# A change to a kernel

A Trainium2 kernel in Tile for eight cores. Each change is traced through the code before it is run; then its result is given, and at the end why.

## The inputs

From the reference program:

~~~python
kernel_name = 'mk_metaformer_d1_conv_nchw512_r4_4e329b'
~~~

The reference program's inputs, by name, type and shape, before any split over the cores:

~~~text
x: bfloat16 [4, 128, 32, 32]
L0_conv_w_scale1: bfloat16 [32, 128, 1, 1]
L0_conv_gn1_g: bfloat16 [32]
L0_conv_gn1_b: bfloat16 [32]
L0_conv_w_cata: bfloat16 [9, 32, 3, 3]
L0_conv_w_catb: bfloat16 [9, 32, 3, 3]
L0_conv_w_catc: bfloat16 [9, 32, 3, 3]
L0_conv_w_catd: bfloat16 [9, 32, 3, 3]
L0_conv_w_scale2: bfloat16 [32, 160, 1, 1]
L0_conv_gn2_g: bfloat16 [32]
L0_conv_gn2_b: bfloat16 [32]
L0_conv_w_scale3: bfloat16 [128, 32, 1, 1]
L0_conv_gn3_g: bfloat16 [128]
L0_conv_gn3_b: bfloat16 [128]
L0_ffn_gate_w: bfloat16 [8, 128]
L0_ffn_w1: bfloat16 [8, 512, 128]
L0_ffn_b1: bfloat16 [8, 512]
L0_ffn_w2: bfloat16 [8, 128, 512]
L0_ffn_b2: bfloat16 [8, 128]
~~~

## The kernel

This version passes the check below.

~~~python
import numpy as np
import ml_dtypes
import concourse.bass as bass
import concourse.tile as tile
from concourse import mybir
from concourse.libnrt import (
    PhysicalAddress,
    get_dma_mask_from_physical,
    logical_to_physical_core_id,
)
BF = mybir.dt.bfloat16
F32 = mybir.dt.float32
AF = mybir.ActivationFunctionType
OP = mybir.AluOpType
AX = mybir.AxisListType
DILS = (1, 4, 8, 12)
GROUPS = [list(range(8))]
def input_shard_spec():
    return {"x": (("core_a", "core_b"), None, None, None)}
def _bf(a):
    return np.ascontiguousarray(a).astype(ml_dtypes.bfloat16)
def _const_a():
    p = np.arange(128)
    return _bf(np.concatenate([np.eye(128), np.eye(128) - 1.0 / 128, np.full((128, 128), 1.0 / 128)], axis=1))
def _const_b():
    p = np.arange(128)
    g1 = (p[:, None] % 32 == p[None, :] % 32) / 1024.0
    g2 = (p[:, None] // 4 == p[None, :] // 4) / 8.0
    g3 = (p[:, None] // 4 == p[None, :] // 4) / 4.0
    segm = np.broadcast_to((np.arange(32) % 8 != 0) * 1.0, (128, 32))
    bm = (p[:, None] % 4 == np.arange(4)[None, :]) * 1.0
    return _bf(np.concatenate([g1, g2, g3, segm, bm], axis=1))
def _const_w():
    ewc = np.zeros((36, 4, 4, 4, 9))
    for d in range(4):
        for k in range(9):
            for b in range(4):
                ewc[9 * d + k, b, d, b, k] = 1.0
    ew2 = np.zeros((36, 4, 32, 4))
    for o in range(32):
        for b in range(4):
            ew2[o, b, o, b] = 1.0
    return _bf(np.concatenate([ewc.reshape(36, 576), ew2.reshape(36, 512)], axis=1))
def _const_m():
    q = np.eye(128).reshape(128, 4, 32)
    z = np.zeros((128, 32))
    return _bf(
        np.stack(
            [
                np.concatenate([q[:, 0], q[:, 1], z, z, q[:, 2], q[:, 3]], axis=1),
                np.concatenate([q[:, 2], q[:, 3], q[:, 0], q[:, 1], z, z], axis=1),
            ]
        )
    )
def _win(t, i, j, d):
    slot = 4 + (i - 1) * (4 if d == 1 else d // 4)
    c = 12 + (j - 1) * d
    return t[:, slot, c : c + 32, :].rearrange("p c r -> p (c r)")
def kernel(tc, ins, outs):
    nc = tc.nc
    with (
        tc.sbuf_pool(name="sb", bufs=1) as sb,
        tc.psum_pool(name="pwt", bufs=1) as pwt,
    ):
        gath = sb.tile([128, 4, 8, 128], BF, name="gath")
        yx = sb.tile([128, 130], F32, name="yx")
        with tc.collective(
            replica_groups=GROUPS, shared_outs=[gath[:], yx[:]], sems=5
        ) as cc:
            with tc.manual_schedule(
                engines={mybir.EngineType.PE, mybir.EngineType.Activation, mybir.EngineType.DVE}
            ):
                _body(tc, nc, ins, outs[0], sb, pwt, gath, yx, cc)
def _arms(tc):
    for arm in tc.SwitchCoreId([mybir.EngineType.Pool]):
        rank = arm.logical % 8
        base = arm.logical - rank
        def route(r):
            phys = logical_to_physical_core_id(base + r, arm.node_id_4)
            pa = PhysicalAddress.from_phys(phys)
            return pa.pnc, pa.rid, get_dma_mask_from_physical(arm.pa.phys, phys)
        def mask_between(r, s):
            a = logical_to_physical_core_id(base + r, arm.node_id_4)
            b = logical_to_physical_core_id(base + s, arm.node_id_4)
            return get_dma_mask_from_physical(a, b)
        yield rank, route, mask_between
def _body(tc, nc, ins, out, sb, pwt, gath, yx, cc):
    V, S, G, T = nc.vector, nc.scalar, nc.gpsimd, nc.tensor
    ca_d = nc.inline_tensor(_const_a(), name="kca")
    cb_d = nc.inline_tensor(_const_b(), name="kcb")
    cw_d = nc.inline_tensor(_const_w(), name="kcw")
    cm_d = nc.inline_tensor(_const_m(), name="kcm")
    x0 = ins["x"][0]
    xw = sb.tile([128, 2, 512], BF, name="xw")
    xo = sb.tile([128, 512], BF, name="xo")
    ca = sb.tile([128, 384], BF, name="ca")
    cb = sb.tile([128, 384 + 36], BF, name="cb")
    cw = sb.tile([36, 1088], BF, name="cw")
    mk = sb.tile([128, 192], BF, name="mk")
    w1c = sb.tile([32, 128], BF, name="w1c")
    wc = sb.tile([36, 288], BF, name="wc")
    w2c = sb.tile([32, 160], BF, name="w2c")
    w3c = sb.tile([128, 32], BF, name="w3c")
    prm = sb.tile([128, 6], BF, name="prm")
    w1s = sb.tile([128, 8, 4, 128], BF, name="w1s")
    w2s = sb.tile([128, 8, 512], BF, name="w2s")
    gw = sb.tile([8, 128], BF, name="gw")
    b2s = sb.tile([8, 128], BF, name="b2s")
    b1s = sb.tile([128, 8, 4], BF, name="b1s")
    xdw = sb.tile([128, 9, 56, 4], BF, name="xdw")
    tb = sb.tile([128, 512], BF, name="tb")
    eps = sb.tile([128, 2], F32, name="eps")
    eps2 = sb.tile([128, 2], F32, name="eps2")
    wz = sb.tile([128, 1], BF, name="wz")
    V.memset(wz[:], 0.0)
    for s in range(2):
        nc.sync.dma_start(
            out=xw[:, s, :].rearrange("p (r c) -> p r c", r=16), in_=x0[:, 16 * s : 16 * s + 16, :]
        )
    S.dma_start(out=ca[:], in_=ca_d[:, :])
    S.dma_start(out=w1c[:], in_=ins["L0_conv_w_scale1"][:, :, 0, 0])
    S.dma_start(out=cb[:], in_=cb_d[:, :])
    S.dma_start(out=cw[:], in_=cw_d[:, :])
    S.preload_act_table_set("natural_log_exp_and_others")
    pid = nc.sync.partition_id()
    half = nc.sync.snap(pid % 2)
    for q, n in enumerate("abcd"):
        nc.sync.dma_start(
            out=wc[9 * q : 9 * q + 9, :],
            in_=ins["L0_conv_w_cat" + n][:, :, :, :].rearrange("k c i j -> k (c i j)"),
        )
    nc.sync.dma_start(out=w2c[:], in_=ins["L0_conv_w_scale2"][:, :, 0, 0])
    nc.sync.dma_start(out=mk[:], in_=cm_d[bass.ds(half, 1), :, :].rearrange("a p i -> (a p) i"))
    for q, n in enumerate(("gn1_g", "gn1_b", "gn2_g", "gn2_b")):
        src = ins["L0_conv_" + n][:]
        G.dma_start(
            out=prm[:, q : q + 1],
            in_=bass.AP(src.tensor, src.offset, [[0, 4], [1, 32], [1, 1]] if q < 2 else [[1, 32], [0, 4], [1, 1]]),
        )
    for q, n in enumerate(("gn3_g", "gn3_b")):
        G.dma_start(out=prm[:, 4 + q : 5 + q], in_=ins["L0_conv_" + n][:].unsqueeze(1))
    for hh in range(2):
        e0 = 4 * hh
        nc.sync.dma_start(
            out=w2s[:, e0 : e0 + 4], in_=ins["L0_ffn_w2"][e0 : e0 + 4].rearrange("e d h -> d e h")
        )
    for hh in range(2):
        e0 = 4 * hh
        nc.sync.dma_start(
            out=w1s[:, e0 : e0 + 4],
            in_=ins["L0_ffn_w1"][e0 : e0 + 4].rearrange("e (p j) d -> p e j d", j=4),
        )
    G.dma_start(out=b1s[:], in_=ins["L0_ffn_b1"][:, :].rearrange("e (p j) -> p e j", j=4))
    G.dma_start(out=gw[:], in_=ins["L0_ffn_gate_w"][:, :])
    G.dma_start(out=w3c[:], in_=ins["L0_conv_w_scale3"][:, :, 0, 0])
    G.dma_start(out=b2s[:], in_=ins["L0_ffn_b2"][:, :])
    nc.sync.dma_start(
        out=xo[:].rearrange("p (r c) -> p r c", r=16), in_=x0[:, bass.ds(half * 16, 16), :]
    )
    V.memset(eps[:, 0:1], 1e-6)
    V.memset(eps[:, 1:2], 1e-5)
    V.memset(eps2[:, 0:1], 0.0)
    V.memset(eps2[:, 1:2], 1e-5)
    V.memset(xdw[:, :, 0:12, :], 0.0)
    V.memset(xdw[:, :, 44:56, :], 0.0)
    V.memset(tb[96:128, :], 1.0)
    ident = ca[:, 0:128]
    center = ca[:, 128:256]
    ones = ca[:, 256:384]
    segm = cb[:, 384:416]
    bm = cb[:, 416:420]
    ewc = cw[:, 0:576].rearrange("p (b n) -> p b n", b=4)
    ew2 = cw[:, 576:1088].rearrange("p (b n) -> p b n", b=4)
    gs = sb.tile([128, 3, 128], F32, name="gs")
    prf = sb.tile([128, 6], F32, name="prf")
    G.tensor_copy(prf[:], prm[:])
    w1m = sb.tile([128, 8, 4, 128], BF, name="w1m")
    gn = sb.tile([8, 128], BF, name="gn")
    w3r = sb.tile([128, 32, 4], BF, name="w3r")
    for e in range(8):
        G.tensor_sub(
            w1m[:, e, :, 0:127], w1s[:, e, :, 0:127], w1s[:, e, :, 127:128].to_broadcast([128, 4, 127])
        )
        G.tensor_copy(w1m[:, e, :, 127:128], b1s[:, e, :].unsqueeze(2))
        if e == 0:
            G.tensor_scalar(gn[:], gw[:, 127:128].to_broadcast([8, 128]), -1.0, 0.0, OP.mult, OP.add)
            G.tensor_copy(w3r[:], w3c[:].unsqueeze(2).to_broadcast([128, 32, 4]))
    w1t = sb.tile([128, 32], BF, name="w1t")
    w1h = sb.tile([128, 32], BF, name="w1h")
    w1l = sb.tile([128, 32], BF, name="w1l")
    wcd = sb.tile([128, 9, 144], BF, name="wcd")
    w2b = sb.tile([128, 5, 128], BF, name="w2b")
    w3t = sb.tile([128, 4, 128], BF, name="w3t")
    gwt = sb.tile([128, 8], BF, name="gwt")
    w1T = sb.tile([128, 8, 4, 128], BF, name="w1T")
    w2T = sb.tile([128, 8, 4, 128], BF, name="w2T")
    todo = [(1, e) for e in range(8)] + [(0, e) for e in range(8)]
    def copy(eng, o, i):
        (V.tensor_copy if eng == "V" else S.copy)(o, i)
    def fill(engs):
        for eng in engs:
            if not todo:
                return
            which, e = todo.pop(0)
            wq = pp.tile([128, 4, 128], BF, name="wq", tag="wt", bufs=2)
            for j in range(4):
                src = w2s[:, e, :].rearrange("p (h j) -> p h j", j=4)[:, :, j] if which else w1m[:, e, j, :]
                T.transpose(wq[:, j, :], src, ident)
            copy(eng, (w2T if which else w1T)[:, e], wq[:])
    def prep_wc(g, eng):
        wq = pp.tile([128, 512], F32, name="wq", tag="wt", bufs=2)
        for u in range(3):
            tap = 3 * g + u
            a = wc[:, tap : tap + 1]
            lt = bass.AP(a.tensor, a.offset, [list(a.ap[0]), [9, 32]])
            for b in range(4):
                T.matmul(
                    wq[32 * b : 32 * b + 32, 144 * u : 144 * u + 144],
                    lhsT=lt,
                    rhs=ewc[0:36, b, :],
                    start=True,
                    stop=True,
                    tile_position=(0, 32 * b),
                )
        copy(eng, wcd[:, 3 * g : 3 * g + 3, :].rearrange("p t n -> p (t n)"), wq[:, 0:432])
    def prep_w2(qs, eng):
        wq = pp.tile([128, 512], F32, name="wq", tag="wt", bufs=2)
        for u, q in enumerate(qs):
            for b in range(4):
                T.matmul(
                    wq[32 * b : 32 * b + 32, 128 * u : 128 * u + 128],
                    lhsT=w2c[:, 32 * q : 32 * q + 32],
                    rhs=ew2[0:32, b, :],
                    start=True,
                    stop=True,
                    tile_position=(0, 32 * b),
                )
        n = len(qs)
        copy(eng, w2b[:, qs[0] : qs[0] + n, :].rearrange("p q n -> p (q n)"), wq[:, 0 : 128 * n])
    def prep_w3(eng):
        wq = pp.tile([128, 512], F32, name="wq", tag="wt", bufs=2)
        T.matmul(
            wq[:, 0:128], lhsT=w3r[:].rearrange("p o b -> p (o b)"), rhs=ident, start=True, stop=True
        )
        T.matmul(wq[:, 128:136], lhsT=gw[:], rhs=ca[0:8, 0:8], start=True, stop=False)
        T.matmul(
            wq[:, 128:136], lhsT=gn[:], rhs=ca[0:8, 0:8], start=False, stop=True
        )
        V.tensor_mul(
            w3t[:],
            wq[:, 0:128].unsqueeze(1).to_broadcast([128, 4, 128]),
            bm.unsqueeze(2).to_broadcast([128, 4, 128]),
        )
        copy(eng, gwt[:], wq[:, 128:136])
    def rms(out, g, b, gp):
        gv = out[:, 3:5]
        V.tensor_add(gv, gp[:], eps2[:])
        V.scalar_tensor_tensor(out[:, 2:3], gv[:, 0:1], gv[:, 0:1], gv[:, 1:2], OP.mult, OP.subtract, reverse1=True)
        S.activation(out[:, 2:3], out[:, 2:3], AF.Ln)
        S.activation(out[:, 2:3], out[:, 2:3], AF.Exp, scale=-0.5)
        V.tensor_mul(out[:, 0:1], out[:, 2:3], g)
        V.scalar_tensor_tensor(out[:, 1:2], gv[:, 0:1], out[:, 0:1], b, OP.mult, OP.subtract, reverse1=True)
    ysb = sb.tile([128, 130], F32, name="ysb")
    x1 = sb.tile([128, 512], F32, name="x1")
    x1b = sb.tile([128, 512], BF, name="x1b")
    with tc.psum_pool(name="pp", bufs=1) as pp:
        def bank(shape, name, dt=F32):
            return pp.tile(shape, dt, name=name, tag="b", bufs=5)
        wp = bank([128, 512], "wp")
        def warm(n):
            for _ in range(n):
                T.matmul(
                    wp[:],
                    lhsT=wz[:].to_broadcast([128, 128]),
                    rhs=wz[:].to_broadcast([128, 512]),
                    start=True,
                    stop=True,
                )
        warm(6)
        xc = [bank([128, 512], "xc%d" % s) for s in range(2)]
        for s in range(2):
            T.matmul(xc[s][:], lhsT=center, rhs=xw[:, s, :], start=True, stop=True)
        p1 = pp.tile([128, 2, 32], F32, name="p1", tag="wt", bufs=2)
        T.matmul(p1[:, 0, :], lhsT=w1c[:], rhs=ca[0:32, 0:32], start=True, stop=True)
        V.tensor_copy(w1t[:], p1[:, 0, :])
        T.matmul(p1[:, 1, :], lhsT=center, rhs=w1t[:], start=True, stop=True)
        V.tensor_copy(w1h[:], p1[:, 1, :])
        V.tensor_sub(w1l[:], p1[:, 1, :], w1h[:])
        V.tensor_copy(gs[:].rearrange("p a c -> p (a c)"), cb[:, 0:384])
        sq = sb.tile([128, 2, 512], BF, name="sq")
        zr = bank([128, 256], "zr")
        var = bank([128, 256], "var")
        S.activation(sq[:, 0, :], xc[0][:], AF.Square)
        S.activation(sq[:, 1, :], xc[1][:], AF.Square)
        for q in range(4):
            for u, w in enumerate((w1h, w1l)):
                T.matmul(
                    zr[32 * q : 32 * q + 32, :],
                    lhsT=w[:],
                    rhs=xw[:, q // 2, 256 * (q % 2) : 256 * (q % 2) + 256],
                    start=u == 0,
                    stop=u == 1,
                    tile_position=(0, 32 * q),
                )
        for q in range(4):
            T.matmul(
                var[32 * q : 32 * q + 32, :],
                lhsT=ones[:, 0:32],
                rhs=sq[:, q // 2, 256 * (q % 2) : 256 * (q % 2) + 256],
                start=True,
                stop=True,
                tile_position=(0, 32 * q),
            )
        rstd = sb.tile([128, 256], F32, name="rstd")
        S.activation(rstd[:], var[:], AF.Ln, bias=eps[:, 0:1])
        S.activation(rstd[:], rstd[:], AF.Exp, scale=-0.5)
        warm(3)
        zs = sb.tile([128, 256], F32, name="zs")
        st1 = sb.tile([128, 2], F32, name="st1")
        ab1 = sb.tile([128, 5], F32, name="ab1")
        V.tensor_tensor_reduce(zs[:], zr[:], rstd[:], 1.0, 0.0, OP.mult, OP.add, accum_out=st1[:, 0:1])
        prep_wc(0, "V")
        prep_wc(1, "V")
        zq = sb.tile([128, 256], F32, name="zq")
        S.activation(zq[:], zs[:], AF.Square, accum_out=st1[:, 1:2])
        gp1 = pwt.tile([128, 2], F32, name="gp1", tag="sm")
        T.matmul(gp1[:], lhsT=gs[:, 0, :], rhs=st1[:], start=True, stop=True)
        prep_wc(2, "S")
        rms(ab1, prf[:, 0:1], prf[:, 1:2], gp1)
        xd = sb.tile([128, 256], BF, name="xd")
        S.activation(xd[:], zs[:], AF.Relu, bias=ab1[:, 1:2], scale=ab1[:, 0:1])
        prep_w2([0, 1, 2], "V")
        prep_w2([3, 4], "V")
        zw = [bank([128, 512], "zw%d" % s) for s in range(2)]
        cuts = []
        for b in range(4):
            i = 0
            while i < 28:
                rho = 4 * b - 12 + i
                if rho < 0:
                    q, r, l = 2 + (16 + rho) // 8, (16 + rho) % 8, mk[:, 64 + 32 * ((16 + rho) // 8) :]
                elif rho < 16:
                    q, r, l = rho // 8, rho % 8, mk[:, 32 * (rho // 8) :]
                else:
                    q, r, l = 2 + (rho - 16) // 8, (rho - 16) % 8, mk[:, 128 + 32 * ((rho - 16) // 8) :]
                n = min(8 - r, 28 - i)
                if i < 16:
                    n = min(n, 16 - i)
                cuts.append((b, i, n, q, r, l))
                i += n
        cuts.sort(key=lambda c: (c[1], c[0]))
        for b, i, n, q, r, l in cuts:
            T.matmul(
                zw[i // 16][32 * b : 32 * b + 32, (i % 16) * 32 : (i % 16 + n) * 32],
                lhsT=l[:, 0:32],
                rhs=xd[:, 32 * r : 32 * (r + n)],
                start=True,
                stop=True,
                tile_position=(0, 32 * b),
            )
        def put(eng, slot, n, src):
            copy(eng, xdw[:, slot : slot + n, 12:44, :], src.rearrange("p (g r c) -> p g c r", g=n, c=32))
        put("S", 3, 2, zw[0][:, 256:512])
        put("V", 5, 1, zw[1][:, 0:128])
        put("S", 0, 1, zw[0][:, 352:480])
        copy("V", xdw[:, 8, 12:44, 0:3], zw[0][:, 416:512].rearrange("p (r c) -> p c r", c=32))
        copy("V", xdw[:, 8, 12:44, 3:4], zw[1][:, 0:32].rearrange("p (r c) -> p c r", c=32))
        put("S", 1, 2, zw[0][:, 0:256])
        put("V", 6, 2, zw[1][:, 128:384])
        lg = bank([128, 4, 36], "lg")
        Y = bank([128, 128], "Y")
        lgv = lg[:].rearrange("p d (b k) -> p (d b) k", b=4)
        mx = sb.tile([128, 16], F32, name="mx")
        ls = sb.tile([128, 16, 9], F32, name="ls")
        ex = sb.tile([128, 16, 9], F32, name="ex")
        sm = sb.tile([128, 16], F32, name="sm")
        rs = sb.tile([128, 16], F32, name="rs")
        E = sb.tile([128, 4, 9, 4], BF, name="E")
        Gs = sb.tile([128, 4, 9, 128], BF, name="Gs")
        P = sb.tile([128, 4, 9, 128], BF, name="P")
        order = [4, 1, 8, 12]
        widx = [1, 0, 2, 3]
        def logits(u):
            d, di = order[u], widx[u]
            for tap in range(9):
                i, j = divmod(tap, 3)
                T.matmul(
                    lg[:, u, :],
                    lhsT=_win(xdw, i, j, d),
                    rhs=wcd[:, tap, 36 * di : 36 * di + 36],
                    start=tap == 0,
                    stop=tap == 8,
                )
        gi = [0]
        def proj(u, i):
            d, di = order[u], widx[u]
            gi[0] += 1
            g = (
                bank([128, 3, 128], "g")
                if gi[0] % 5 in (1, 2, 3)
                else pp.tile([128, 3, 128], F32, name="gw", tag="wt", bufs=2)
            )
            for j in range(3):
                T.matmul(g[:, j, :], lhsT=_win(xdw, i, j, d), rhs=w2b[:, 1 + di, :], start=True, stop=True)
            return g
        def soft1(u0, n):
            r = slice(4 * u0, 4 * (u0 + n))
            V.tensor_reduce(mx[:, r], lgv[:, r], AX.X, OP.max)
            V.tensor_sub(ls[:, r], lgv[:, r], mx[:, r].unsqueeze(2).to_broadcast([128, 4 * n, 9]))
            S.activation(ex[:, r], ls[:, r], AF.Exp)
        def soft2(u0, n):
            r = slice(4 * u0, 4 * (u0 + n))
            V.tensor_reduce(sm[:, r], ex[:, r], AX.X, OP.add)
            V.reciprocal(rs[:, r], sm[:, r])
            V.tensor_mul(
                E[:, u0 : u0 + n].rearrange("p d k b -> p d b k"),
                ex[:, r].rearrange("p (d b) k -> p d b k", b=4),
                rs[:, r].rearrange("p (d b) -> p d b", b=4).unsqueeze(3).to_broadcast([128, n, 4, 9]),
            )
        def prod(u, k0, k1, src):
            V.tensor_mul(
                P[:, u, k0:k1].rearrange("p k (o b) -> p k o b", b=4),
                src.rearrange("p k (o b) -> p k o b", b=4),
                E[:, u, k0:k1].unsqueeze(2).to_broadcast([128, k1 - k0, 32, 4]),
            )
        def accum(u, last=False):
            for k in range(9):
                T.matmul(Y[:], lhsT=P[:, u, k, :], rhs=ident, start=False, stop=last and k == 8)
        def evac(u, i, g):
            S.copy(Gs[:, u, 3 * i : 3 * i + 3, :], g[:])
        logits(0)
        logits(1)
        soft1(0, 2)
        T.matmul(Y[:], lhsT=w2b[:, 0, :], rhs=_win(xdw, 1, 1, 1), start=True, stop=False)
        for i in range(3):
            evac(0, i, proj(0, i))
        logits(2)
        logits(3)
        soft2(0, 2)
        soft1(2, 2)
        prod(0, 0, 9, Gs[:, 0])
        for i in range(3):
            evac(1, i, proj(1, i))
        accum(0)
        soft2(2, 2)
        prod(1, 0, 9, Gs[:, 1])
        for i in range(3):
            evac(2, i, proj(2, i))
        accum(1)
        g = proj(3, 0)
        evac(3, 0, g)
        g1 = proj(3, 1)
        g2 = proj(3, 2)
        prod(2, 0, 9, Gs[:, 2])
        accum(2)
        prod(3, 3, 6, g1[:])
        prod(3, 6, 9, g2[:])
        prod(3, 0, 3, Gs[:, 3, 0:3])
        accum(3, last=True)
        sty = sb.tile([128, 6], F32, name="sty")
        S.copy(ysb[:, 0:128], Y[:])
        V.bn_stats(sty[:], Y[:])
        V.bn_aggr(ysb[:, 128:130], sty[:])
        V.scalar_tensor_tensor(
            ysb[:, 129:130], ysb[:, 128:129], ysb[:, 128:129], ysb[:, 129:130], OP.mult, OP.add
        )
        for rank, route, _ in _arms(tc):
            pnc, rid, mask = route(rank ^ 1)
            cc.remote_dma(
                yx[:], ysb[:], remote_sem=cc.sems[0], pid=pnc, routing_id=rid, dma_engine_mask=mask
            )
            cc.wait_inc(cc.sems[0], bin(mask).count("1"), acquire=[yx[:]])
        prep_w3("V")
        fill("VSVVSVVSVVSVVSVV")
        ab2 = sb.tile([128, 5], F32, name="ab2")
        gp2 = pwt.tile([128, 2], F32, name="gp2", tag="sm")
        T.matmul(gp2[:], lhsT=gs[:, 1, :], rhs=ysb[:, 128:130], start=True, stop=False)
        T.matmul(gp2[:], lhsT=gs[:, 1, :], rhs=yx[:, 128:130], start=False, stop=True)
        rms(ab2, prf[:, 2:3], prf[:, 3:4], gp2)
        y2 = sb.tile([128, 2, 128], BF, name="y2")
        z3 = [bank([128, 512], "z3%d" % s) for s in range(2)]
        st3 = sb.tile([128, 2, 6], F32, name="st3")
        mv3 = sb.tile([128, 2], F32, name="mv3")
        ab3 = sb.tile([128, 5], F32, name="ab3")
        for s in range(2):
            S.activation(
                y2[:, s, :], (ysb if s == 0 else yx)[:, 0:128], AF.Relu, bias=ab2[:, 1:2], scale=ab2[:, 0:1]
            )
            for b in range(4):
                T.matmul(
                    z3[s][:, 128 * b : 128 * b + 128],
                    lhsT=w3t[:, b, :],
                    rhs=y2[:, s, :],
                    start=True,
                    stop=True,
                )
            V.bn_stats(st3[:, s, :], z3[s][:])
        V.bn_aggr(mv3[:], st3[:])
        V.scalar_tensor_tensor(mv3[:, 1:2], mv3[:, 0:1], mv3[:, 0:1], mv3[:, 1:2], OP.mult, OP.add)
        gp3 = pwt.tile([128, 2], F32, name="gp3", tag="sm")
        T.matmul(gp3[:], lhsT=gs[:, 2, :], rhs=mv3[:], start=True, stop=True)
        rms(ab3, prf[:, 4:5], prf[:, 5:6], gp3)
        r3 = sb.tile([128, 512], F32, name="r3")
        xc2 = bank([128, 512], "xc2")
        var2 = bank([128, 512], "var2")
        sq2 = sb.tile([128, 512], BF, name="sq2")
        rstd2 = sb.tile([128, 512], F32, name="rstd2")
        hv = [slice(256 * h, 256 * h + 256) for h in range(2)]
        for h in hv:
            S.activation(
                r3[:, h].rearrange("p (b r c) -> p b c r", b=2, r=4),
                z3[0][:, h].rearrange("p (b c r) -> p b c r", b=2, r=4),
                AF.Relu,
                bias=ab3[:, 1:2],
                scale=ab3[:, 0:1],
            )
            V.tensor_add(x1b[:, h], r3[:, h], xo[:, h])
            T.matmul(xc2[:, h], lhsT=center, rhs=x1b[:, h], start=True, stop=True)
        for h in hv:
            G.tensor_add(x1[:, h], r3[:, h], xo[:, h])
            S.activation(sq2[:, h], xc2[:, h], AF.Square)
            T.matmul(var2[:, h], lhsT=ones, rhs=sq2[:, h], start=True, stop=True)
        for h in hv:
            S.activation(rstd2[:, h], var2[:, h], AF.Ln, bias=eps[:, 1:2])
        for h in hv:
            S.activation(rstd2[:, h], rstd2[:, h], AF.Exp, scale=-0.5)
            V.tensor_mul(tb[0:127, h], xc2[0:127, h], rstd2[0:127, h])
        S.preload_act_table_set("gelu_and_others")
    comb = sb.tile([128, 4, 8], F32, name="comb")
    cT = sb.tile([8, 512], BF, name="cT")
    acc = sb.tile([128, 4, 128], F32, name="acc")
    accb = sb.tile([128, 4, 128], BF, name="accb")
    osb = sb.tile([128, 4, 128], BF, name="osb")
    def router():
        combb = sb.tile([128, 4, 8], BF, name="combb")
        lp = pwt.tile([128, 4, 8], F32, name="lp", tag="sm")
        for t in range(4):
            T.matmul(lp[:, t, :], lhsT=tb[:, 128 * t : 128 * t + 128], rhs=gwt[:], start=True, stop=True)
        lgt = sb.tile([128, 4, 8], F32, name="lgt")
        V.tensor_copy(lgt[:], lp[:])
        m8 = sb.tile([128, 4, 8], F32, name="m8")
        for t in range(4):
            V.max(m8[:, t, :], lgt[:, t, :])
        m2 = m8[:, :, 1:2].to_broadcast([128, 4, 8])
        gt = sb.tile([128, 4, 8], F32, name="gt")
        eq = sb.tile([128, 4, 8], F32, name="eq")
        cn = sb.tile([128, 4, 8], F32, name="cn")
        c0 = sb.tile([128, 4], F32, name="c0")
        mm = sb.tile([128, 4], F32, name="mm")
        dl = sb.tile([128, 4, 8], F32, name="dl")
        th = sb.tile([128, 4, 8], F32, name="th")
        V.tensor_add(mm[:], m8[:, :, 0], m8[:, :, 1])
        V.scalar_tensor_tensor(
            dl[:], lgt[:], 2.0, mm[:].unsqueeze(2).to_broadcast([128, 4, 8]), OP.mult, OP.subtract
        )
        S.activation(th[:], dl[:], AF.Tanh, scale=0.5)
        V.tensor_tensor(gt[:], lgt[:], m2, OP.is_gt)
        V.tensor_tensor(eq[:], lgt[:], m2, OP.is_equal)
        V.tensor_tensor_scan(
            cn[:].rearrange("p t e -> p (t e)"), segm, eq[:].rearrange("p t e -> p (t e)"), 0.0, OP.mult, OP.add
        )
        V.tensor_reduce(c0[:], gt[:], AX.X, OP.add)
        V.tensor_add(cn[:], cn[:], c0[:].unsqueeze(2).to_broadcast([128, 4, 8]))
        V.scalar_tensor_tensor(cn[:], cn[:], 2.0, eq[:], OP.is_le, OP.mult)
        V.tensor_add(gt[:], gt[:], cn[:])
        V.tensor_scalar(th[:], th[:], 0.5, 0.5, OP.mult, OP.add)
        V.tensor_mul(comb[:], th[:], gt[:])
        G.tensor_copy(combb[:], comb[:])
        return combb
    def comb_t(combb):
        ct = pwt.tile([8, 512], BF, name="ct", tag="sm")
        for t in range(4):
            T.transpose(ct[:, 128 * t : 128 * t + 128], combb[:, t, :], ident)
        V.tensor_copy(cT[:], ct[:])
    with tc.psum_pool(name="p3", bufs=1) as p3, tc.sbuf_pool(name="sbh", bufs=3) as sbh:
        steps = [(t, p) for t in range(4) for p in range(4)]
        hs, gss = {}, {}
        def mm1(n):
            t, p = steps[n]
            h = p3.tile([128, 8, 128], F32, name="h", tag="h", bufs=2)
            for u in range(8):
                T.matmul(
                    h[:, u, :],
                    lhsT=w1T[:, 2 * p + u // 4, u % 4, :],
                    rhs=tb[:, 128 * t : 128 * t + 128],
                    start=True,
                    stop=True,
                )
            hs[n] = h
        def act(n):
            hg = sbh.tile([128, 8, 128], BF, name="hg")
            S.activation(hg[:], hs.pop(n)[:], AF.Gelu)
            gss[n] = hg
        def mm2(n):
            t, p = steps[n]
            hg = gss.pop(n)
            y = p3.tile([128, 2, 128], F32, name="y", tag="y", bufs=2)
            for u in range(8):
                T.matmul(
                    y[:, u // 4, :],
                    lhsT=hg[:, u, :],
                    rhs=w2T[:, 2 * p + u // 4, u % 4, :],
                    start=u % 4 == 0,
                    stop=u % 4 == 3,
                )
            for v in range(2):
                e = 2 * p + v
                if e == 0:
                    V.tensor_scalar_mul(acc[:, t, :], y[:, v, :], comb[:, t, e : e + 1])
                else:
                    V.scalar_tensor_tensor(
                        (accb if e == 7 else acc)[:, t, :],
                        y[:, v, :],
                        comb[:, t, e : e + 1],
                        acc[:, t, :],
                        OP.mult,
                        OP.add,
                    )
        def finish(t):
            o = p3.tile([128, 128], F32, name="o", tag="o")
            T.matmul(o[:], lhsT=b2s[:], rhs=cT[:, 128 * t : 128 * t + 128], start=True, stop=False)
            T.matmul(o[:], lhsT=accb[:, t, :], rhs=ident, start=False, stop=True)
            V.tensor_add(osb[:, t, :], o[:], x1[:, 128 * t : 128 * t + 128])
            V.tensor_add(gath[:, t, 0, :], o[:], x1[:, 128 * t : 128 * t + 128])
            for rank, route, mask_between in _arms(tc):
                if rank == 0:
                    total = sum(bin(mask_between(r, 0)).count("1") for r in range(1, 8))
                    cc.wait_inc(cc.sems[1 + t], total, acquire=[gath[:, t]])
                else:
                    pnc, rid, mask = route(0)
                    cc.remote_dma(
                        gath[:, t, rank, :],
                        osb[:, t, :],
                        remote_sem=cc.sems[1 + t],
                        pid=pnc,
                        routing_id=rid,
                        dma_engine_mask=mask,
                    )
            for g in range(4):
                nc.sync.dma_start(
                    out=out[g, :, :, :]
                    .rearrange("c (h t r) w -> t c h (r w)", h=2, t=4)[t],
                    in_=gath[:, t, 2 * g : 2 * g + 2, :],
                    cond=pid == 0,
                )
        mm1(0)
        combb = router()
        act(0)
        mm1(1)
        for n in range(16):
            if n + 1 < 16:
                act(n + 1)
            mm2(n)
            if n == 0:
                comb_t(combb)
            if n + 2 < 16:
                mm1(n + 2)
            if n % 4 == 0 and n:
                finish(n // 4 - 1)
        finish(3)
~~~

## The check

Each version is built for the chip and then run in the instruction-level simulator with its race detector on. The run must end, and the outputs must be finite and agree with the reference within bounds. A version can fail by a data race, a semaphore race, a deadlock, NaN or inf, wrong values, a read of memory that it has not written, or a refusal by the build. The simulator fills memory that was never written with NaN and refuses most reads of bytes that still belong to an earlier tile. Tile gives a tile its slot at its first write; tiles of one tag take their slots in the order in which the code first writes them, while other ready work may be reordered; a deadlock over slots is found when the kernel is built. The race detector takes semaphore waits and drains, with what follows from them, as order. Queue order serves between TensorE's matmuls and transposes, except in the row-tile case below; on another engine it does not order a compute instruction's write after an earlier compute instruction's read, whatever the distance. It also counts as data races, when nothing orders them, two engines on one PSUM bank and 32-partition quadrant, reads included; two matmuls from different row tiles of one tiling mode into one bank and quadrant; and two Pool instructions in which different Q7 cores both read or both write the same 16 partitions, the cores being counted from each operand's start partition. A wait on an engine's compute instruction covers its earlier compute instructions. Most reads of SBUF or PSUM bytes last written under another tensor's name are refused, padding included.

## Change 1, to the kernel above

~~~diff
--- before.py
+++ after.py
@@ -117,11 +117,11 @@
         nc.sync.dma_start(
             out=xw[:, s, :].rearrange("p (r c) -> p r c", r=16), in_=x0[:, 16 * s : 16 * s + 16, :]
         )
+    S.preload_act_table_set("natural_log_exp_and_others")
     S.dma_start(out=ca[:], in_=ca_d[:, :])
     S.dma_start(out=w1c[:], in_=ins["L0_conv_w_scale1"][:, :, 0, 0])
     S.dma_start(out=cb[:], in_=cb_d[:, :])
     S.dma_start(out=cw[:], in_=cw_d[:, :])
-    S.preload_act_table_set("natural_log_exp_and_others")
     pid = nc.sync.partition_id()
     half = nc.sync.snap(pid % 2)
     for q, n in enumerate("abcd"):
@@ -142,13 +142,13 @@
     for hh in range(2):
         e0 = 4 * hh
         nc.sync.dma_start(
-            out=w2s[:, e0 : e0 + 4], in_=ins["L0_ffn_w2"][e0 : e0 + 4].rearrange("e d h -> d e h")
+            out=w1s[:, e0 : e0 + 4],
+            in_=ins["L0_ffn_w1"][e0 : e0 + 4].rearrange("e (p j) d -> p e j d", j=4),
         )
     for hh in range(2):
         e0 = 4 * hh
         nc.sync.dma_start(
-            out=w1s[:, e0 : e0 + 4],
-            in_=ins["L0_ffn_w1"][e0 : e0 + 4].rearrange("e (p j) d -> p e j d", j=4),
+            out=w2s[:, e0 : e0 + 4], in_=ins["L0_ffn_w2"][e0 : e0 + 4].rearrange("e d h -> d e h")
         )
     G.dma_start(out=b1s[:], in_=ins["L0_ffn_b1"][:, :].rearrange("e (p j) -> p e j", j=4))
     G.dma_start(out=gw[:], in_=ins["L0_ffn_gate_w"][:, :])
@@ -194,15 +194,18 @@
     gwt = sb.tile([128, 8], BF, name="gwt")
     w1T = sb.tile([128, 8, 4, 128], BF, name="w1T")
     w2T = sb.tile([128, 8, 4, 128], BF, name="w2T")
-    todo = [(1, e) for e in range(8)] + [(0, e) for e in range(8)]
+    todo = [(w, e) for e in range(8) for w in (0, 1)]
     def copy(eng, o, i):
         (V.tensor_copy if eng == "V" else S.copy)(o, i)
-    def fill(engs):
-        for eng in engs:
+    def fill(engs, tags="w"):
+        for n, eng in enumerate(engs):
             if not todo:
                 return
             which, e = todo.pop(0)
-            wq = pp.tile([128, 4, 128], BF, name="wq", tag="wt", bufs=2)
+            if tags[n % len(tags)] == "w":
+                wq = pp.tile([128, 4, 128], BF, name="wq", tag="wt", bufs=2)
+            else:
+                wq = pp.tile([128, 4, 128], BF, name="wqb", tag="b", bufs=5)
             for j in range(4):
                 src = w2s[:, e, :].rearrange("p (h j) -> p h j", j=4)[:, :, j] if which else w1m[:, e, j, :]
                 T.transpose(wq[:, j, :], src, ident)
@@ -252,14 +255,17 @@
             bm.unsqueeze(2).to_broadcast([128, 4, 128]),
         )
         copy(eng, gwt[:], wq[:, 128:136])
-    def rms(out, g, b, gp):
+    def rms(out, g, b, gp, meanwhile=None):
         gv = out[:, 3:5]
         V.tensor_add(gv, gp[:], eps2[:])
         V.scalar_tensor_tensor(out[:, 2:3], gv[:, 0:1], gv[:, 0:1], gv[:, 1:2], OP.mult, OP.subtract, reverse1=True)
         S.activation(out[:, 2:3], out[:, 2:3], AF.Ln)
         S.activation(out[:, 2:3], out[:, 2:3], AF.Exp, scale=-0.5)
+        V.tensor_mul(gv[:, 1:2], gv[:, 0:1], g)
+        if meanwhile:
+            meanwhile()
         V.tensor_mul(out[:, 0:1], out[:, 2:3], g)
-        V.scalar_tensor_tensor(out[:, 1:2], gv[:, 0:1], out[:, 0:1], b, OP.mult, OP.subtract, reverse1=True)
+        V.scalar_tensor_tensor(out[:, 1:2], gv[:, 1:2], out[:, 2:3], b, OP.mult, OP.subtract, reverse1=True)
     ysb = sb.tile([128, 130], F32, name="ysb")
     x1 = sb.tile([128, 512], F32, name="x1")
     x1b = sb.tile([128, 512], BF, name="x1b")
@@ -267,22 +273,23 @@
         def bank(shape, name, dt=F32):
             return pp.tile(shape, dt, name=name, tag="b", bufs=5)
         wp = bank([128, 512], "wp")
-        def warm(n):
+        def warm(n, wp, cols=512):
             for _ in range(n):
                 T.matmul(
-                    wp[:],
+                    wp[:, 0:cols],
                     lhsT=wz[:].to_broadcast([128, 128]),
-                    rhs=wz[:].to_broadcast([128, 512]),
+                    rhs=wz[:].to_broadcast([128, cols]),
                     start=True,
                     stop=True,
                 )
-        warm(6)
+        warm(5, wp)
         xc = [bank([128, 512], "xc%d" % s) for s in range(2)]
         for s in range(2):
             T.matmul(xc[s][:], lhsT=center, rhs=xw[:, s, :], start=True, stop=True)
         p1 = pp.tile([128, 2, 32], F32, name="p1", tag="wt", bufs=2)
         T.matmul(p1[:, 0, :], lhsT=w1c[:], rhs=ca[0:32, 0:32], start=True, stop=True)
         V.tensor_copy(w1t[:], p1[:, 0, :])
+        warm(2, wp, 256)
         T.matmul(p1[:, 1, :], lhsT=center, rhs=w1t[:], start=True, stop=True)
         V.tensor_copy(w1h[:], p1[:, 1, :])
         V.tensor_sub(w1l[:], p1[:, 1, :], w1h[:])
@@ -292,6 +299,18 @@
         var = bank([128, 256], "var")
         S.activation(sq[:, 0, :], xc[0][:], AF.Square)
         S.activation(sq[:, 1, :], xc[1][:], AF.Square)
+        def var_mm(qs):
+            for q in qs:
+                T.matmul(
+                    var[32 * q : 32 * q + 32, :],
+                    lhsT=ones[:, 0:32],
+                    rhs=sq[:, q // 2, 256 * (q % 2) : 256 * (q % 2) + 256],
+                    start=True,
+                    stop=True,
+                    tile_position=(0, 32 * q),
+                )
+        var_mm((0, 1))
+        var_mm((2, 3))
         for q in range(4):
             for u, w in enumerate((w1h, w1l)):
                 T.matmul(
@@ -302,35 +321,27 @@
                     stop=u == 1,
                     tile_position=(0, 32 * q),
                 )
-        for q in range(4):
-            T.matmul(
-                var[32 * q : 32 * q + 32, :],
-                lhsT=ones[:, 0:32],
-                rhs=sq[:, q // 2, 256 * (q % 2) : 256 * (q % 2) + 256],
-                start=True,
-                stop=True,
-                tile_position=(0, 32 * q),
-            )
         rstd = sb.tile([128, 256], F32, name="rstd")
         S.activation(rstd[:], var[:], AF.Ln, bias=eps[:, 0:1])
         S.activation(rstd[:], rstd[:], AF.Exp, scale=-0.5)
-        warm(3)
+        prep_wc(0, "V")
+        prep_wc(1, "V")
         zs = sb.tile([128, 256], F32, name="zs")
         st1 = sb.tile([128, 2], F32, name="st1")
         ab1 = sb.tile([128, 5], F32, name="ab1")
         V.tensor_tensor_reduce(zs[:], zr[:], rstd[:], 1.0, 0.0, OP.mult, OP.add, accum_out=st1[:, 0:1])
-        prep_wc(0, "V")
-        prep_wc(1, "V")
         zq = sb.tile([128, 256], F32, name="zq")
         S.activation(zq[:], zs[:], AF.Square, accum_out=st1[:, 1:2])
         gp1 = pwt.tile([128, 2], F32, name="gp1", tag="sm")
         T.matmul(gp1[:], lhsT=gs[:, 0, :], rhs=st1[:], start=True, stop=True)
         prep_wc(2, "S")
+        warm(3, wp)
         rms(ab1, prf[:, 0:1], prf[:, 1:2], gp1)
         xd = sb.tile([128, 256], BF, name="xd")
         S.activation(xd[:], zs[:], AF.Relu, bias=ab1[:, 1:2], scale=ab1[:, 0:1])
         prep_w2([0, 1, 2], "V")
         prep_w2([3, 4], "V")
+        warm(4, wp, 128)
         zw = [bank([128, 512], "zw%d" % s) for s in range(2)]
         cuts = []
         for b in range(4):
@@ -429,10 +440,12 @@
         def evac(u, i, g):
             S.copy(Gs[:, u, 3 * i : 3 * i + 3, :], g[:])
         logits(0)
+        g00 = proj(0, 0)
         logits(1)
         soft1(0, 2)
         T.matmul(Y[:], lhsT=w2b[:, 0, :], rhs=_win(xdw, 1, 1, 1), start=True, stop=False)
-        for i in range(3):
+        evac(0, 0, g00)
+        for i in (1, 2):
             evac(0, i, proj(0, i))
         logits(2)
         logits(3)
@@ -471,12 +484,12 @@
             )
             cc.wait_inc(cc.sems[0], bin(mask).count("1"), acquire=[yx[:]])
         prep_w3("V")
-        fill("VSVVSVVSVVSVVSVV")
+        fill("SVSVSVV", "wbbwbwb")
         ab2 = sb.tile([128, 5], F32, name="ab2")
         gp2 = pwt.tile([128, 2], F32, name="gp2", tag="sm")
         T.matmul(gp2[:], lhsT=gs[:, 1, :], rhs=ysb[:, 128:130], start=True, stop=False)
         T.matmul(gp2[:], lhsT=gs[:, 1, :], rhs=yx[:, 128:130], start=False, stop=True)
-        rms(ab2, prf[:, 2:3], prf[:, 3:4], gp2)
+        rms(ab2, prf[:, 2:3], prf[:, 3:4], gp2, lambda: fill("V"))
         y2 = sb.tile([128, 2, 128], BF, name="y2")
         z3 = [bank([128, 512], "z3%d" % s) for s in range(2)]
         st3 = sb.tile([128, 2, 6], F32, name="st3")
@@ -494,18 +507,25 @@
                     start=True,
                     stop=True,
                 )
+            fill("V", "b") if s == 0 else fill("SSS", "wwb")
             V.bn_stats(st3[:, s, :], z3[s][:])
         V.bn_aggr(mv3[:], st3[:])
         V.scalar_tensor_tensor(mv3[:, 1:2], mv3[:, 0:1], mv3[:, 0:1], mv3[:, 1:2], OP.mult, OP.add)
         gp3 = pwt.tile([128, 2], F32, name="gp3", tag="sm")
         T.matmul(gp3[:], lhsT=gs[:, 2, :], rhs=mv3[:], start=True, stop=True)
-        rms(ab3, prf[:, 4:5], prf[:, 5:6], gp3)
+        rms(ab3, prf[:, 4:5], prf[:, 5:6], gp3, lambda: fill("V"))
+        fill("V")
         r3 = sb.tile([128, 512], F32, name="r3")
         xc2 = bank([128, 512], "xc2")
-        var2 = bank([128, 512], "var2")
+        rb = bank([128, 512], "rb")
+        wp2 = pp.tile([128, 512], F32, name="wp2", tag="wt", bufs=2)
+        var2 = pwt.tile([128, 4], F32, name="var2", tag="sm")
         sq2 = sb.tile([128, 512], BF, name="sq2")
-        rstd2 = sb.tile([128, 512], F32, name="rstd2")
+        xcs = sb.tile([128, 512], F32, name="xcs")
+        ln2 = sb.tile([128, 4], F32, name="ln2")
+        rstd2 = sb.tile([128, 4], BF, name="rstd2")
         hv = [slice(256 * h, 256 * h + 256) for h in range(2)]
+        warm(8, wp2, 128)
         for h in hv:
             S.activation(
                 r3[:, h].rearrange("p (b r c) -> p b c r", b=2, r=4),
@@ -516,15 +536,29 @@
             )
             V.tensor_add(x1b[:, h], r3[:, h], xo[:, h])
             T.matmul(xc2[:, h], lhsT=center, rhs=x1b[:, h], start=True, stop=True)
-        for h in hv:
+            warm(2, wp2, 128)
+        for i, h in enumerate(hv):
             G.tensor_add(x1[:, h], r3[:, h], xo[:, h])
             S.activation(sq2[:, h], xc2[:, h], AF.Square)
-            T.matmul(var2[:, h], lhsT=ones, rhs=sq2[:, h], start=True, stop=True)
+            V.tensor_copy(xcs[:, h], xc2[:, h])
+            for t in (2 * i, 2 * i + 1):
+                T.matmul(
+                    var2[:, t : t + 1], lhsT=sq2[:, 128 * t : 128 * t + 128], rhs=ones[:, 0:1], start=True, stop=True
+                )
+        S.activation(ln2[:], var2[:], AF.Ln, bias=eps[:, 1:2])
+        S.activation(rstd2[:], ln2[:], AF.Exp, scale=-0.5)
+        warm(6, wp2, 128)
+        for t in range(4):
+            T.matmul(
+                rb[:, 128 * t : 128 * t + 128],
+                lhsT=rstd2[:, t : t + 1].to_broadcast([128, 128]),
+                rhs=ident,
+                start=True,
+                stop=True,
+            )
+        warm(6, wp2, 128)
         for h in hv:
-            S.activation(rstd2[:, h], var2[:, h], AF.Ln, bias=eps[:, 1:2])
-        for h in hv:
-            S.activation(rstd2[:, h], rstd2[:, h], AF.Exp, scale=-0.5)
-            V.tensor_mul(tb[0:127, h], xc2[0:127, h], rstd2[0:127, h])
+            V.tensor_mul(tb[0:127, h], rb[0:127, h], xcs[0:127, h])
         S.preload_act_table_set("gelu_and_others")
     comb = sb.tile([128, 4, 8], F32, name="comb")
     cT = sb.tile([8, 512], BF, name="cT")
@@ -636,16 +670,15 @@
                         routing_id=rid,
                         dma_engine_mask=mask,
                     )
-            for g in range(4):
+            for h in range(2):
                 nc.sync.dma_start(
-                    out=out[g, :, :, :]
-                    .rearrange("c (h t r) w -> t c h (r w)", h=2, t=4)[t],
-                    in_=gath[:, t, 2 * g : 2 * g + 2, :],
+                    out=out.rearrange("g c (h t r) w -> h t c g (r w)", h=2, t=4)[h, t],
+                    in_=gath[:, t].rearrange("c (g h) n -> h c g n", h=2)[h],
                     cond=pid == 0,
                 )
         mm1(0)
+        act(0)
         combb = router()
-        act(0)
         mm1(1)
         for n in range(16):
             if n + 1 < 16:
~~~

### Trace

1. The hunks, in order.
- The activation-table preload moves ahead of the ACT-queue loads; the `w1s` and `w2s` loads swap.
- `todo` becomes an interleaved list, and `fill` gains `tags`, so it may take tag "b" (bufs=5) as well as "wt" (bufs=2).
- `rms` overwrites `gv[:, 1:2]` and takes a `meanwhile` callback.
- `warm` takes a tile and a width. There are new warm calls on `wp`, and `var_mm` goes ahead of the `zr` matmuls.
- `prep_wc(0)` and `prep_wc(1)` move ahead of the `zs` reduce.
- `proj(0, 0)` moves between `logits(0)` and `logits(1)`.
- The single 16-letter `fill` is replaced by several short ones.
- The second norm uses a token-major `var2` [128,4] in tag "sm", plus `ln2`, a BF `rstd2`, `xcs`, and `rb` and `wp2` in PSUM.
- The output DMAs go from four by `g` to two by `h`, and `act(0)` precedes `router()`.

2. Preload and loads. Neither hunk alters contents: `w1s` and `w2s` are still loaded in full, four experts per DMA. The Pool loop reads `w1s` and writes `w1m[:, e]` for e = 0..7, unchanged. Closed.

3. `rms`. Does overwriting `gv[:, 1:2]` spoil the variance? The first `scalar_tensor_tensor` has already consumed it into `out[:, 2:3]`, and the new `tensor_mul` comes later on the same engine, with the write-after-read tracked through the same tile. The new shift is b − (mean·g)·rstd, where the old one was b − mean·(rstd·g). These are equal. All operands are F32 SBUF columns starting at partition 0. Closed.

4. `warm` on `wp`. Tag "b" gets wp, xc0, xc1, zr and var, five slots. The last use, `warm(4, wp, 128)`, comes before `zw[0]` is first written by the cuts matmuls, and only then does a sixth tile need a slot. No later instruction uses `wp`. Bank contents are discarded. The zero operands come from `wz`, set by `V.memset(wz[:], 0.0)`. Closed.

5. `var_mm` and `zr`. `var_mm` for q = 0..3 reads `sq[:, q // 2]`, both halves written by the Square activations printed above it. Each q writes one quadrant of `var` with `start=True`. `zr` lies in another bank, with a first/accumulate pair per quadrant. These are column tiles of one full row tile, so no row-tile conflict arises.

6. Early "wt" order: p1, wq(wc0), wq(wc1), wq(wc2), wq(w2), wq(w2). wc1 needs p1's slot, whose last reader is `V.tensor_sub(w1l...)`, earlier on DVE. wc2 needs wc0's slot, freed by the DVE copy. No cycle.

7. `g00`. gi = 1 gives tag "b". First writes run zw0, zw1, lg, g00, Y, which is five, reusing wp, xc0, xc1, zr and var, all of whose readers come earlier. The next projection (gi = 2) takes zw0's slot, whose `put` copies are earlier in code. `evac(0, 0, g00)` waits only on matmuls already issued. No deadlock.

8. Does the new set of `fill` calls empty `todo`? The list is `[(w, e) for e in range(8) for w in (0, 1)]`, 16 entries, and `fill` pops one entry per letter of `engs`.
- `fill("SVSVSVV", "wbbwbwb")`: 7 letters, total 7; entries (0,0),(1,0),(0,1),(1,1),(0,2),(1,2),(0,3).
- rms(ab2) with `lambda: fill("V")`: total 8; entry (1,3).
- s = 0, `fill("V", "b")`: total 9; entry (0,4).
- s = 1, `fill("SSS", "wwb")`: total 12; entries (1,4),(0,5),(1,5).
- rms(ab3) with `lambda: fill("V")`: total 13; entry (0,6).
- `fill("V")`: total 14; entry (1,6).

The call `rms(ab1, ...)` passes no `meanwhile`. The old string "VSVVSVVSVVSVVSVV" had 16 letters. Entries (0,7) and (1,7) therefore remain in `todo`, and no later line calls `fill`; pool `pp` closes after the gelu preload.

9. Does anything else write `w1T[:, 7]` or `w2T[:, 7]`? The only writer is `copy(eng, (w2T if which else w1T)[:, e], wq[:])`. No memset covers them. Both are single-buffer tiles of `sb` under their own names, so those bytes have had no writer at all.

10. Who reads them? `mm1(n)` uses `w1T[:, 2 * p + u // 4, u % 4, :]`. For n = 0, p = 0 gives experts 0 and 1, both written. For n = 2, p = 2 gives 4 and 5, written. For n = 3, p = 3 and u = 4..7 give expert 7, unwritten. `mm1(3)` is issued in the loop at n = 1. With NaN fill, h[:, 4:8] becomes NaN, since a contraction over NaN weights is NaN. Gelu carries it into `hg`, and `mm2(3)` multiplies it by `w2T[:, 7]`, also NaN. The e = 7 instruction writes `accb[:, 0, :]`. A zero gate `comb` does not mask it, as 0·NaN is NaN. `finish(0)` then puts it in `osb` and `gath`. This holds on every schedule and every core.

11. Remaining slots in the tail. "b" holds z3_0, z3_1, the wqb tiles (each copied out directly), xc2 and rb, at most four long-lived with copied ones freed. `wp2` takes a "wt" slot. `var2` follows gp3 in "sm", whose reader is the first add in `rms`; `lp` follows `var2` after the Ln. No cycle.

12. The norm algebra. `var2[:, t]` = sq2ᵀ · (1/128), giving a per-token variance on partitions. `rb` = broadcast(rstd2)ᵀ · ident puts the rstd of each token in every row. Each `var2` column is a complete single matmul, so a later `start=True` clearing bits is harmless: as the Trainium skill's PSUM page says, the data stays. ACT and DVE both read `xc2`'s bank, with Tile ordering same-bank pairs. `tensor_mul` has one PSUM input. BF rounding of rstd costs well under one percent.

13. Output. `gath[:, t]` with "(g h)" indexes slot 2g + h, and `out` takes h, t, c, g likewise. The mapping matches the old one, and partitions stay in dim 0. `act(0)` before `router()` needs only `mm1(0)`; `lp` still gets its slot.

14. The forecast. The certain fault is the 14 of 16 transposes: expert 7's transposed weights are read without ever having been written. The bytes belong to no earlier tile, so rather than a refusal over ownership, the likely form is the simulator's fill value showing as NaN in `h` at n = 3 and onward. A report as an unwritten read is the nearest alternative. No race or deadlock was found that would be met before it.

Verdict before the run: it produces NaN or inf (chance of passing: 3 in 100).

### Result

The version read memory that it had not written, or went out of bounds.

~~~text
concourse.bass_interp.WorkerFailure: Worker process crashed during simulation: 1 (exit code 1), 2 (exit code 1), 3 (exit code 1), 4 (exit code 1), 5 (exit code 1), 6 (exit code 1), 7 (exit code 1), 8 (exit code 1)
Worker 1 raised RuntimeError: Attempt to read data for sbuf tensor w1T_197 (id: 41) accessed memory that's uninitialized
(The other workers' errors are in this exception's `raised`, and on stderr.)
~~~

## Trying a fix

Step 8 of the trace found this: 14 of 16 entries popped, expert 7 left over. Worker 1's message names `w1T_197` (id 41), the `w1T` tile whose block 7 step 10 has `mm1(3)` read. Two more pops before `pp` closes supply both blocks, `w2T[:, 7]` included.

~~~diff
--- before.py
+++ after.py
@@ -515,5 +515,5 @@
         T.matmul(gp3[:], lhsT=gs[:, 2, :], rhs=mv3[:], start=True, stop=True)
         rms(ab3, prf[:, 4:5], prf[:, 5:6], gp3, lambda: fill("V"))
-        fill("V")
+        fill("VSV")
         r3 = sb.tile([128, 512], F32, name="r3")
         xc2 = bank([128, 512], "xc2")
~~~

The letters now add up to 7+1+1+3+1+3 = 16, so every block of `w1T` and `w2T` is written. The two added tiles rotate through the two "wt" slots, each freed by a copy printed before the next need, and `wp2` follows them; no cycle appears. The remaining risk is a race or a value fault in the second norm or the new output DMAs; the stopped run never reached those DMAs. Chance of passing: 88 in 100.

The patched version passed the check.

The run confirms the cure: with the last call at three letters, the check passes with the new slots, norm and output DMAs in place. The added order is what the two more `fill` letters bring, and no part of the change is given up. The patched version was not run on a chip. No run tested the other hunks alone.

## Why change 1 failed

The deciding rule comes from the check and the message: most reads of SBUF or PSUM bytes that were never written are refused at the read itself, before any value can flow on. That `mm1(3)` made the read is likely, since the message gives no instruction. Before the change one string of 16 letters emptied `todo`.

The result on a chip would be unreliable too (inferred from the code, not run): nothing in the code would stop the read, and expert 7 would be computed from whatever bytes lay there.

The trace in hindsight. The fault was found, but the form of failure was not: NaN was forecast, while the run stopped at the read. Step 8 decided it, and its count holds, as does the expert index in step 10.

Step 10 is false in "With NaN fill, h[:, 4:8] becomes NaN": the read of `w1T` was refused, so nothing was shown to flow on. Step 14 is false in "the likely form is the simulator's fill value showing as NaN"; it had named the unwritten read only as "the nearest alternative". Both rested on a guess that the read would go through; the NaN fill itself is stated in the check.

The failing run bears out step 9 for `w1T`; `w2T` is not named. That run did not settle the norm and output doubts of the other steps, but the patched version keeps those lines and passes.

To carry over. When one call that drains a work list is split into several, add up the items each call takes, callbacks included, compare with the list's length, and check that each item's destination is written before its first read.
